# A change to a kernel

A Trainium2 kernel in Tile. Each change is traced through the code before it is run; then its result is given, and at the end why.

## The inputs

The reference program's inputs, by name, type and shape:

~~~text
L0_attn_input_tensor: float32 [8, 512, 256]
L0_attn_ln_gamma: float32 [256]
L0_attn_ln_beta: float32 [256]
L0_attn_W_in: float32 [256, 1160]
L0_attn_b_in: float32 [1160]
L0_attn_A_log: float32 [8]
L0_attn_D_skip: float32 [8]
L0_attn_dt_bias: float32 [8]
L0_attn_W_out: float32 [512, 256]
L0_attn_b_out: float32 [256]
L0_ffn_Wq: float32 [256, 256]
L0_ffn_bq: float32 [256]
L0_ffn_Wk: float32 [256, 256]
L0_ffn_bk: float32 [256]
L0_ffn_Wv: float32 [256, 256]
L0_ffn_bv: float32 [256]
L0_ffn_Wo: float32 [256, 256]
L0_ffn_bo: float32 [256]
L0_ffn_router_w: float32 [256, 1]
L0_ffn_router_b: float32 [1]
L0_ffn_W1: float32 [4, 256, 1024]
L0_ffn_b1: float32 [4, 1024]
L0_ffn_W2: float32 [4, 1024, 256]
L0_ffn_b2: float32 [4, 256]
L0_ffn_ln1_g: float32 [256]
L0_ffn_ln1_b: float32 [256]
L0_ffn_ln2_g: float32 [256]
L0_ffn_ln2_b: float32 [256]
~~~

## The kernel

This version passes the check below. Parts that the changes do not touch are left out, as marked.

~~~python
from contextlib import ExitStack
import concourse.bass as bass
import concourse.tile as tile
from concourse import mybir
from concourse.masks import make_identity, make_upper_triangular, make_lower_triangular
from concourse._compat import with_exitstack
F32 = mybir.dt.float32
FR = mybir.dt.float32r
BF = mybir.dt.bfloat16
I32 = mybir.dt.int32
AF = mybir.ActivationFunctionType
ALU = mybir.AluOpType
AX = mybir.AxisListType
P = 128
DM = 256
KD = DM // P
BATCH = 8
SEQ = 512
NC = SEQ // P
INNER = 512
STATE = 64
MH = 8
MHD = INNER // MH
PROJ = 2 * INNER + 2 * STATE + MH
AH = 16
AD = DM // AH
SLOT = 32
NG = AH * SLOT // P
GH = P // SLOT
NE = 4
DFF = 1024
NF = DFF // P
EPS = 1e-5
R_GAM = 0
R_BET = 2
R_BQ = 4
R_BK = 6
R_BV = 8
R_BIN = 10
R_ALL = 19
@with_exitstack
def mamba_attention_experts(ctx: ExitStack, tc: tile.TileContext, x, ln_g, ln_b, W_in, b_in, A_log, D_skip, dt_bias, W_out,
                            b_out, Wq, bq, Wk, bk, Wv, bv, Wo, bo, router_w, router_b, W1, b1, W2, b2, ln1_g, ln1_b, ln2_g,
                            ln2_b, out):
    nc = tc.nc
    PSUM = bass.MemoryType.PSUM
    cp = ctx.enter_context(tc.tile_pool(name="const", bufs=1))
    small = ctx.enter_context(tc.tile_pool(name="small", bufs=3))
    def const(shape, name, dtype=F32, pool=cp):
        return pool.tile(shape, dtype, tag=name, name=name)
    xv = x.rearrange("b (c p) d -> b p c d", p=P)
    ov = out.rearrange("b (c p) d -> b p c d", p=P)
    orow = out.rearrange("b s d -> (b s) d")
    NT = BATCH * NC + NE - 1
    ystack = ExitStack()
    yp = ystack.enter_context(tc.tile_pool(name="ypool", bufs=1, side="right"))
    Y = [const([P, NC, DM + 1], f"y{b}", pool=yp) for b in range(BATCH)]
    KEY = const([P, BATCH * NC], "KEY")
    ROW = const([P, BATCH * NC], "ROW", I32)
    TE, TE1, TE2, TE3 = (const([1, NT], f"TE{i}", I32) for i in range(4))
    drs = ctx.enter_context(tc.tile_pool(name="d_sorted", bufs=1, space=bass.MemoryType.DRAM))
    SX = drs.tile([NT * P, DM + 1], F32, tag="SX", name="SX")
    def Yx(b):
        return Y[b][:, :, 0:DM]
    ident = const([P, P], "ident")
    make_identity(nc, ident)
    mhalf = const([P, NC], "mhalf")
    nc.gpsimd.memset(mhalf, -0.5)
    col = const([P, R_ALL], "col")
    def bcast(vec, n, name, pool=cp):
        t = const([P, n], name, pool=pool)
        nc.scalar.dma_start(out=t, in_=vec.partition_broadcast(P))
        return t
    g1_bc = bcast(ln1_g, DM, "g1_bc")
    b1_bc = bcast(ln1_b, DM, "b1_bc")
    g2_bc = bcast(ln2_g, DM, "g2_bc")
    rb_bc = bcast(router_b, 1, "rb_bc")
    rw_bc = bcast(router_w.rearrange("d o -> (d o)"), DM, "rw_bc")
    def over_tiles(t):
        return t[:, None, :].to_broadcast([P, NC, DM])
    def moments(src, tag):
        st = small.tile([P, NC, 6], F32, tag="bn_st", name=f"st_{tag}")
        mv = small.tile([P, NC, 2], F32, tag="bn_mv", name=f"mv_{tag}")
        for c in range(NC):
            nc.vector.bn_stats(st[:, c, :], src[:, c, :])
            nc.vector.bn_aggr(mv[:, c, :], st[:, c, :])
        ve = small.tile([P, NC], F32, tag="bn_ve", name=f"ve_{tag}")
        nc.vector.tensor_scalar(ve, mv[:, :, 1], EPS, None, ALU.add)
        rstd = small.tile([P, NC], F32, tag="bn_rs", name=f"rs_{tag}")
        nc.gpsimd.tensor_tensor(rstd, ve, mhalf, ALU.pow)
        return mv, rstd
    def normalize(dst, src, tag):
        mv, rstd = moments(src, tag)
        for c in range(NC):
            nc.vector.tensor_scalar(dst[:, c, :], src[:, c, :], mv[:, c, 0:1], rstd[:, c : c + 1], ALU.subtract, ALU.mult)
    MV = const([P, BATCH, NC, 2], "MV")
# ... lines 97 to 130 stand in the diff
                    r, h, l = raw[:, k, us], hi[:, k, us], lo[:, k, us]
                    if by_head:
                        r = r.rearrange("p (h e) -> p h e", e=AD)
                        h, l = (t.rearrange("p (e h) -> p h e", e=AD) for t in (h, l))
# ... lines 135 to 170 stand in the diff
            nc.vector.scalar_tensor_tensor(dtl[:, k, :], dtw[:, k, :], g, dth[:, k, :], ALU.mult, ALU.subtract)
        SQ = [[const([P, 8, SEQ], f"sq{i}{hf}", BF, pool=wp) for hf in range(2)] for i in range(2)]
        SK = [[const([P, 8, SEQ], f"sk{i}{hf}", BF, pool=wp) for hf in range(2)] for i in range(2)]
        for i in range(2):
            for hf in range(2):
# ... lines 176 to 182 stand in the diff
        for b in range(BATCH):
            nc.gpsimd.iota(Y[b][:, :, DM : DM + 1].bitcast(I32), pattern=[[P, NC], [1, 1]], base=b * SEQ, channel_multiplier=1)
        Vw = [const([P, NC, AH, SLOT], f"Vw{i}", pool=wp) for i in range(2)]
        for v in Vw:
            nc.gpsimd.memset(v, 1.0)
# ... lines 188 to 195 stand in the diff
                    nc.vector.bn_aggr(MV[:, b, c, :], bn[:, c, :])
                ve = small.tile([P, NC], F32, tag="bn_ve", name=f"ve_x{b}")
                nc.vector.tensor_scalar(ve, MV[:, b, :, 1], EPS, None, ALU.add)
                nc.gpsimd.tensor_tensor(RS[:, b, :], ve, mhalf, ALU.pow)
                v2 = small.tile([P, NC], F32, tag="bn_v2", name=f"v2_{b}")
                nc.vector.tensor_tensor(v2, RS[:, b, :], RS[:, b, :], ALU.mult)
                nc.vector.tensor_tensor(v2, v2, MV[:, b, :, 1], ALU.mult)
                nc.vector.tensor_scalar(v2, v2, EPS, None, ALU.add)
# ... lines 204 to 210 stand in the diff
                ps = bank(ps_m, f"ps_t{b}_{k}")
                for c in range(NC):
                    nc.tensor.transpose(ps[:, c * P : (c + 1) * P], Y[b][:, c, k * P : (k + 1) * P], ident)
                hi, lo = st["x"][k]
                nc.scalar.copy(hi, ps)
                nc.vector.tensor_tensor(lo, ps, hi, ALU.subtract)
                if k == KD - 1:
                    nc.gpsimd.tensor_tensor(Yx(b), Yx(b), over_tiles(bo_bc), ALU.add)
            def project(i, hf):
                wh, wl = (Wq2, Wk2)[i]
                ps = bank(ps_m, f"ps_p{b}_{i}_{hf}")
                n = 0
                for k in range(KD):
                    for w, x in ((wh, 0), (wl, 0), (wh, 1)):
# ... lines 225 to 232 stand in the diff
                nc.gpsimd.tensor_tensor(parts[:, 2, :], rest, parts[:, 1, :], ALU.subtract)
                nc.sync.dma_start(out=st["D"][i][:, hf * P : (hf + 1) * P, :].rearrange("x p n -> p x n"), in_=parts)
            def values(cc):
                ps = bank(ps_m, f"ps_v{b}_{cc}")
                for c in range(2):
                    cs = slice((2 * cc + c) * P, (2 * cc + c + 1) * P)
                    n = 0
                    for k in range(KD):
                        for x, w in ((0, 0), (0, 1), (1, 0)):
                            nc.tensor.matmul(ps[:, c * DM : (c + 1) * DM], st["x"][k][x][:, cs], Wv2[w][:, k, :], start=n == 0, stop=n == 3 * KD - 1)
                            n += 1
                nc.scalar.copy(Vw[b % 2][:, 2 * cc : 2 * cc + 2, :, 0:AD], ps.rearrange("p (c h e) -> p c h e", c=2, e=AD))
            def steps():
                ps = bank(ps_m, f"ps_dt{b}")
                for c in range(NC):
                    n = 0
                    for k in range(KD):
                        for x, w in ((0, dth), (0, dtl), (1, dth)):
                            nc.tensor.matmul(ps[:, c * MH : (c + 1) * MH], st["x"][k][x][:, c * P : (c + 1) * P], w[:, k, :],
                                             start=n == 0, stop=n == 3 * KD - 1)
                            n += 1
                d = DTL[:, b * NC : (b + 1) * NC, :]
                nc.vector.tensor_tensor(d, ps[:, 0 : NC * MH].rearrange("p (c h) -> p c h", h=MH),
                                        R2[:, b, :, None].to_broadcast([P, NC, MH]), ALU.mult)
                nc.vector.tensor_tensor(d, d, dtb[:, None, :].to_broadcast([P, NC, MH]), ALU.add)
            def spread(i, hf):
                S = (SQ, SK)[i][b % 2][hf]
                D = st["D"][i][:, hf * P : (hf + 1) * P, :].rearrange("x (e h) n -> x e (h n)", e=AD)
# ... lines 261 to 263 left out
                else:
                    for r, n, x in ((0, 3, 0), (3, 2, 1), (5, 1, 2)):
                        src = D[x : x + 1].to_broadcast([n, AD, 8 * SEQ]) if n > 1 else D[x]
                        nc.sync.dma_start(out=S[16 * r : 16 * (r + n), :, :].rearrange("p h n -> p (h n)"), in_=src)
            return {"norm": norm, "turn": turn, "project": project, "values": values, "steps": steps, "spread": spread}
        def maxima(b):
            mx = [two.tile([P, NC, 8], F32, tag=f"mx{hf}", name=f"mx{b}_{hf}") for hf in range(2)]
            def unit(n):
                h, c = n // 4, n % 4
                ps = bank(ps_a, f"sa{b}_{n}")
                nc.tensor.matmul(ps, SQ[b % 2][h // 8][0:96, h % 8, c * P : (c + 1) * P], SK[b % 2][h // 8][0:96, h % 8, :],
                                 start=True, stop=True)
                nc.vector.tensor_reduce(mx[h // 8][:, c, h % 8 : h % 8 + 1], ps, AX.X, ALU.max, negate=True)
            def finish(hf):
                mp = two.tile([P, NC, 3, 8], BF, tag="mp", name=f"mp{b}_{hf}")
                rest = two.tile([P, NC, 8], F32, tag="mr", name=f"mr{b}_{hf}")
                nc.vector.tensor_copy(mp[:, :, 0, :], mx[hf])
                nc.vector.tensor_tensor(rest, mx[hf], mp[:, :, 0, :], ALU.subtract)
                nc.vector.tensor_copy(mp[:, :, 1, :], rest)
                nc.vector.tensor_tensor(mp[:, :, 2, :], rest, mp[:, :, 1, :], ALU.subtract)
                ps = ps_m.tile([P, 2, 512], BF, tag="bank", name=f"ps_mx{b}_{hf}")
                for c in range(NC):
                    nc.tensor.transpose(ps[0:24, 0, c * P : (c + 1) * P], mp[:, c, :, :].rearrange("p x h -> p (x h)"), identb)
                mt = two.tile([24, SEQ], BF, tag="mt", name=f"mt{b}_{hf}")
                nc.scalar.copy(mt, ps[0:24, 0, :])
                nc.sync.dma_start(out=SQ[b % 2][hf][96:99, :, :], in_=mt)
            return unit, finish
        def outputs(b):
            st = {"N": dr.tile([GH, 2, AD, NG, SEQ], F32, tag="N", name=f"N{b}"), "R": dr.tile([AH, SEQ], F32, tag="R", name=f"R{b}")}
            def scores(g, c):
                ee = three.tile([P, GH, SEQ], F32, tag="ee", name=f"ee{b}_{g}_{c}")
                steps = []
                for j in range(GH):
                    def one_head(j=j):
                        h = 4 * g + j
                        ps = bank(ps_b, f"sb{b}_{g}_{c}_{j}")
                        nc.tensor.matmul(ps, SK[b % 2][h // 8][0:99, h % 8, c * P : (c + 1) * P], SQ[b % 2][h // 8][0:99, h % 8, :],
                                         start=True, stop=True)
                        nc.scalar.activation(ee[:, j, :], ps, AF.Exp)
                    steps.append(one_head)
                return ee, steps
            def av(g, c, ee):
                if c == 0:
                    st["acc"] = bank(ps_v, f"ps_av{b}_{g}")
                acc = st["acc"]
                for j in range(GH):
                    nc.tensor.matmul(acc[j * SLOT : (j + 1) * SLOT, :], Vw[b % 2][:, c, 4 * g + j, :], ee[:, j, :],
                                     start=c == 0, stop=c == NC - 1)
                if c == NC - 1:
                    U = two.tile([P, SEQ], F32, tag="U", name=f"U{b}_{g}")
                    nc.scalar.copy(U, acc)
                    nc.sync.dma_start(out=st["N"].rearrange("j s e g n -> (j s e) g n")[:, g, :], in_=U)
            def divide():
                N, R = st["N"], st["R"]
                st["a"] = one.tile([P, KD, SEQ], F32, tag="at", name=f"at{b}")
                for s in range(2):
                    nc.sync.dma_start(out=st["a"][64 * s : 64 * s + 64, :, :], in_=N[:, 0, :, 2 * s : 2 * s + 2, :])
                den = two.tile([P, 64], F32, tag="den", name=f"den{b}")
                nc.sync.dma_start(out=den, in_=N[:, 1, 0, :, :].rearrange("j g (x n) -> j g x n", x=8))
                nc.vector.reciprocal(den, den)
                nc.sync.dma_start(out=R.rearrange("h (x n) -> (h x) n", x=8), in_=den)
                rb = one.tile([P, KD, SEQ], F32, tag="rb", name=f"rb{b}")
                for s in range(2):
                    for j in range(GH):
                        nc.sync.dma_start(out=rb[64 * s + 16 * j : 64 * s + 16 * j + 16, :, :],
                                          in_=R[4 * j + 2 * s : 4 * j + 2 * s + 2, :].partition_broadcast(16))
                for k in range(KD):
                    nc.gpsimd.tensor_tensor(st["a"][:, k, :], st["a"][:, k, :], rb[:, k, :], ALU.mult)
            def out_proj(cc):
                ps = bank(ps_m, f"ps_wo{b}_{cc}")
                for c in range(2):
                    cs = slice((2 * cc + c) * P, (2 * cc + c + 1) * P)
                    for k in range(KD):
                        nc.tensor.matmul(ps[:, c * DM : (c + 1) * DM], st["a"][:, k, cs], Wo_sb[:, k, :], start=k == 0, stop=k == KD - 1)
                y = Yx(b)[:, 2 * cc : 2 * cc + 2, :]
                nc.vector.tensor_tensor(y, y, ps.rearrange("p (c d) -> p c d", c=2), ALU.add)
            def norm():
# ... lines 341 to 428 stand in the diff
        key = KEY
        nc.vector.tensor_scalar(key, key, rb_bc[:, 0:1], None, ALU.add)
        ki, kf, up = rt([P, N], "ki", I32), rt([P, N], "kf"), rt([P, N], "up")
        nc.vector.tensor_copy(ki, key)
        nc.vector.tensor_copy(kf, ki)
        nc.vector.tensor_tensor(up, kf, key, ALU.is_gt)
        nc.vector.tensor_tensor(kf, kf, up, ALU.subtract)
        nc.vector.tensor_copy(ki, kf)
        nc.vector.tensor_scalar(ki, ki, NE - 1, None, ALU.bitwise_and)
        nc.vector.tensor_copy(kf, ki)
        oh = rt([P, NE, N], "oh")
        for e in range(NE):
            nc.vector.tensor_scalar(oh[:, e, :], kf, float(e), None, ALU.is_equal)
        below = rt([P, P], "below")
        make_upper_triangular(nc, below, val=1.0, diag=False)
        ones = rt([P, P], "ones")
        nc.gpsimd.memset(ones, 1.0)
        ps = ps_r.tile([P, 2 * P], F32, tag="rank", name="ps_rank")
# ... lines 447 to 453 left out
        for i in range(5):
            d, nxt = 1 << i, sums[i % 2]
            nc.vector.tensor_copy(nxt[:, :, 0:d], cur[:, :, 0:d])
            nc.vector.tensor_tensor(nxt[:, :, d:N], cur[:, :, d:N], cur[:, :, 0 : N - d], ALU.add)
            cur = nxt
        ti, tf, base = rt([P, NE], "ti", I32), rt([P, NE], "tf"), rt([P, NE + 1], "base")
        nc.vector.tensor_scalar(tf, cur[:, :, N - 1], float(P - 1), None, ALU.add)
# ... lines 461 to 464 left out
        for e in range(NE):
            nc.vector.tensor_tensor(base[:, e + 1 : e + 2], base[:, e : e + 1], tf[:, e : e + 1], ALU.add)
        row = rt([P, NE, N], "row")
        nc.vector.tensor_tensor(row, cur, count, ALU.subtract)
        nc.vector.tensor_tensor(row, row, ps[:, 0:P].rearrange("p (e t) -> p e t", e=NE), ALU.add)
        nc.vector.scalar_tensor_tensor(row, base[:, 0:NE, None].to_broadcast([P, NE, N]), float(P), row, ALU.mult, ALU.add)
        nc.vector.tensor_tensor(row, row, oh, ALU.mult)
        rowf = rt([P, N], "rowf")
        nc.vector.tensor_tensor(row[:, 0:2, :], row[:, 0:2, :], row[:, 2:4, :], ALU.add)
        nc.vector.tensor_tensor(rowf, row[:, 0, :], row[:, 1, :], ALU.add)
        nc.vector.tensor_copy(ROW, rowf)
        it, te, ge = rt([1, NT], "it"), rt([1, NT], "te"), rt([1, NT], "ge")
        nc.gpsimd.iota(TE, pattern=[[1, NT]], base=0, channel_multiplier=0)
        nc.vector.tensor_copy(it, TE)
        nc.vector.tensor_scalar(te, it, base[0:1, 1:2], None, ALU.is_ge)
        for e in (2, 3):
            nc.vector.tensor_scalar(ge, it, base[0:1, e : e + 1], None, ALU.is_ge)
            nc.vector.tensor_tensor(te, te, ge, ALU.add)
        nc.vector.tensor_copy(TE, te)
        nc.vector.tensor_scalar(TE2, te, float(DM), None, ALU.mult)
        nc.vector.tensor_scalar(TE1, te, float(DFF), None, ALU.mult)
        nc.vector.tensor_scalar(TE3, te, float(DFF * KD), None, ALU.mult)
        for b in range(BATCH):
            for c in range(NC):
                t = b * NC + c
# ... lines 490 to 549 stand in the diff
        NW = PROJ - MH
        NTL = NW // P
        raw = const([P, KD, NW], "W_raw", pool=one)
        nc.sync.dma_start(out=raw, in_=W_in.rearrange("(k p) n -> p k n", p=P)[:, :, 0:NW])
        W_out_sb = const([P, INNER // P, DM], "W_out_sb", pool=wp)
        nc.sync.dma_start(out=W_out_sb, in_=W_out.rearrange("(k p) n -> p k n", p=P))
# ... lines 556 to 562 stand in the diff
            nc.vector.scalar_tensor_tensor(Wl[:, k, :], raw[:, k, :], g, Wh[:, k, :], ALU.mult, ALU.subtract)
        ps = bank(ps_mm, "ps_bias")
        for t in range(NTL):
            for k in range(KD):
                nc.tensor.matmul(ps[:, t : t + 1], raw[:, k, t * P : (t + 1) * P], col[:, R_BET + k : R_BET + k + 1],
                                 start=k == 0, stop=k == KD - 1)
        bias = const([P, NTL], "bias", pool=wp)
        nc.vector.tensor_tensor(bias, ps[:, 0:NTL], col[:, R_BIN : R_BIN + NTL], ALU.add)
        TN = BATCH * NC
        mean, r1 = MV.rearrange("p b c t -> p (b c) t")[:, :, 0], RS.rearrange("p b c -> p (b c)")
        r12, s1, s2 = (const([P, TN], s, pool=wp) for s in ("r12", "s1", "s2"))
        nc.vector.tensor_tensor(r12, r1, R2.rearrange("p b c -> p (b c)"), ALU.mult)
        nc.vector.tensor_scalar(s1, r1, 1.0, None, ALU.add)
        nc.vector.tensor_tensor(s2, r1, mean, ALU.mult)
        KE = 82
        neg = const([64, 64], "neg", pool=one)
        make_lower_triangular(nc, neg, val=-1e30, diag=False)
        d16 = const([P, MH], "d16", pool=one)
        nc.vector.tensor_tensor(d16, ident[:, 64:72], ident[:, 72:80], ALU.add)
        ER = [const([P, MH, 64], f"ER{i}", FR, pool=wp) for i in range(6)]
        sel = const([P, 1], "sel", pool=one)
        nc.vector.tensor_tensor(sel, ident[:, 80:81], ident[:, 81:82], ALU.add)
        LE = [const([P, NC, 2, P], f"LE{i}", FR, pool=wp) for i in range(2)]
        SL = [const([P, NC, 2, STATE], f"SL{i}", pool=wp) for i in range(2)]
        for t in ER:
            nc.vector.tensor_copy(t[64:128], d16[64:128, :, None].to_broadcast([64, MH, 64]))
            nc.vector.tensor_copy(t[0:64], neg[:, None, :].to_broadcast([64, MH, 64]))
        for t in LE:
            nc.vector.tensor_copy(t.rearrange("p c u s -> p (c u s)"), sel.to_broadcast([P, NC * 2 * P]))
            for c in range(NC):
                nc.vector.tensor_copy(t[0:64, c, 0, 0:64], ident[0:64, 0:64])
                nc.vector.tensor_copy(t[0:64, c, 1, 64:128], ident[0:64, 0:64])
        for t in SL:
            for c in range(NC):
                nc.gpsimd.tensor_copy(t[64:128, c, 0, :], ident[64:128, 64:128])
                nc.gpsimd.tensor_copy(t[0:64, c, 1, :], ident[0:64, 0:64])
        D_bc = bcast(D_skip, MH, "D_bc", one)
        dcol = const([P, 4], "dcol", pool=wp)
        for u in range(2):
            nc.vector.tensor_copy(dcol[64 * u : 64 * u + 64, :], D_bc[64 * u : 64 * u + 64, u::2])
        st = {b: {} for b in range(BATCH)}
        def load(b):
            s = st[b]
            xt = two.tile([P, NC, DM], F32, tag="x", name=f"x{b}")
            nc.sync.dma_start(out=xt, in_=xv[b])
            s["xh"] = one.tile([P, NC, DM], F32, tag="xh", name=f"xh{b}")
            s["xr"] = two.tile([P, NC, DM], F32, tag="xr", name=f"xr{b}")
            for c in range(NC):
                t = b * NC + c
                nc.vector.tensor_scalar(s["xh"][:, c, :], xt[:, c, :], mean[:, t : t + 1], r12[:, t : t + 1], ALU.subtract, ALU.mult)
                nc.vector.tensor_scalar(s["xr"][:, c, :], xt[:, c, :], s1[:, t : t + 1], s2[:, t : t + 1], ALU.mult, ALU.subtract)
            nc.gpsimd.tensor_tensor(s["xr"], s["xr"], over_tiles(ob_bc), ALU.add)
            src = DLOG[1].rearrange("x (t h) s -> x h t s", h=MH)[:, :, b * NC : (b + 1) * NC, :]
            for x in range(2):
                for u in range(2):
                    us = slice(64 * u, 64 * u + 64)
                    nc.sync.dma_start(out=LE[b % 2][64 + 8 * x : 72 + 8 * x, :, u, us].bitcast(F32), in_=src[x, :, :, us])
        def turn(b, k):
            s = st[b]
            ps = bank(ps_mm, f"ps_u{b}_{k}")
            for c in range(NC):
                nc.tensor.transpose(ps[:, c * P : (c + 1) * P], s["xh"][:, c, k * P : (k + 1) * P], ident)
            hi, lo = (one.tile([P, SEQ], FR, tag=f"u{i}{k}", name=f"u{i}{k}_{b}") for i in "hl")
            nc.scalar.copy(hi, ps)
            nc.vector.tensor_tensor(lo, ps, hi, ALU.subtract)
            s["u", k] = hi, lo
        def project(b, t):
            s = st[b]
            ps = bank(ps_mm, f"ps_p{b}_{t}")
            i = 0
            for k in range(KD):
                hi, lo = s["u", k]
                for w, u in ((Wh, hi), (Wl, hi), (Wh, lo)):
# ... lines 636 to 638 left out
            if t < 4:
                if t == 0:
                    s["z"] = two.tile([P, 4, SEQ], F32, tag="z", name=f"z{b}")
                nc.scalar.activation(s["z"][:, t, :], ps, AF.Identity, bias=bc)
            elif t < 8:
                if t == 4:
                    s["xs"] = two.tile([P, 4, SEQ], F32, tag="xs", name=f"xs{b}")
# ... lines 646 to 660 left out
        def xtok(b, c):
# ... lines 662 to 669 left out
            s["xd", c] = two.tile([P, 4, P], F32, tag="xd", name=f"xd{b}_{c}")
            nc.gpsimd.tensor_tensor(s["xd", c], s["xs"][:, :, c * P : (c + 1) * P],
                                    dcol[:, :, None].to_broadcast([P, 4, P]), ALU.mult)
        cnt = [0]
        def decay(b, i):
# ... lines 675 to 692 left out
        def step(b, i):
# ... lines 694 to 696 left out
            xh, mm, ed = s["XH", i], s["m", i], s["ed", i]
# ... lines 698 to 750 left out
    with ExitStack() as p2:
        wp = p2.enter_context(tc.tile_pool(name="w2", bufs=1, reuse_waits='tile'))
        two = p2.enter_context(tc.tile_pool(name="e_two", bufs=2, reuse_waits='tile'))
        three = p2.enter_context(tc.tile_pool(name="e_three", bufs=3, reuse_waits='tile'))
        ps_h = p2.enter_context(tc.tile_pool(name="ps_h", bufs=3, reuse_waits='tile', space=PSUM))
        ps_y = p2.enter_context(tc.tile_pool(name="ps_y", bufs=2, reuse_waits='tile', space=PSUM))
        ps_t = p2.enter_context(tc.tile_pool(name="ps_t", bufs=3, reuse_waits='tile', space=PSUM))
        def bank(pool, name):
            return pool.tile([P, 512], F32, tag="bank", name=name)
        def split_weights(name, view, rows):
            hi = const([P, NE, rows * (DFF * KD // rows)], f"{name}_h", FR, pool=wp)
            lo = const([P, NE, rows * (DFF * KD // rows)], f"{name}_l", FR, pool=wp)
            for e in range(NE):
                raw = two.tile([P, DFF * KD], F32, tag="raw", name=f"{name}_raw{e}")
# ... lines 765 to 776 left out
        def load(t):
# ... lines 778 to 782 left out
            xh = two.tile([P, DM], FR, tag="xh", name=f"xh{t}")
            xl = two.tile([P, DM], FR, tag="xl", name=f"xl{t}")
# ... lines 785 to 801 left out
        def turn(t, h):
            hh = two.tile([P, DFF], FR, tag="hh", name=f"hh{t}")
            hl = two.tile([P, DFF], FR, tag="hl", name=f"hl{t}")
# ... lines 805 to 813 left out
        def second(t, xs, hh, hl, off):
# ... lines 815 to 825 left out
            st = small.tile([P, 6], F32, tag="e_st", name=f"st_e{t}")
# ... lines 827 to 837 left out
        xs, xh, xl = load(0)
        h, off = first(0, xs, xh, xl)
        for t in range(NT):
            if t + 1 < NT:
                nxt = load(t + 1)
            hh, hl = turn(t, h)
# ... lines 844 to 853 left out
def kernel(**inputs):
# ... lines 855 to 858 left out
    arrays, args = {}, []
    for name in _INS:
        a = _np.ascontiguousarray(inputs[name])
        arrays[f"in_{name}_dram"] = a
        args.append(nc.dram_tensor(f"in_{name}_dram", a.shape, mybir.dt.from_np(a.dtype), kind="ExternalInput").ap())
    for i, (shape, dtype) in enumerate(_OUTS):
        dt = mybir.dt.from_np(_np.dtype(dtype))
        args.append(nc.dram_tensor(f"out_{i}_dram", shape, dt, kind="ExternalOutput").ap())
# ... lines 867 to 871 left out
~~~

## The check

Each version is built for the chip and then run in the instruction-level simulator with its race detector on. The run must end, and the outputs must be finite and agree with the reference within bounds. A version can fail by a data race, a semaphore race, a deadlock, NaN or inf, wrong values, a read of memory that it has not written, or a refusal by the build. The simulator fills memory that was never written with NaN and refuses most reads of bytes that still belong to an earlier tile. Tile gives a tile its slot at its first write; tiles of one tag take their slots in the order in which the code first writes them, while other ready work may be reordered; a deadlock over slots is found when the kernel is built.

## Change 1, to the kernel above

~~~diff
--- before.py
+++ after.py
@@ -97,34 +97,34 @@
     RS = const([P, BATCH, NC], "RS")
     R2 = const([P, BATCH, NC], "R2")
     DTL = const([P, BATCH * NC, MH], "DTL")
+    DLOG = [drs.tile([2, BATCH * NC * MH, P], F32, tag=f"DLOG{i}", name=f"DLOG{i}") for i in range(2)]
     with ExitStack() as p1:
-        wp = p1.enter_context(tc.tile_pool(name="aw", bufs=1))
+        ew = p1.enter_context(tc.tile_pool(name="a_ew", bufs=1))
+        eone = p1.enter_context(tc.tile_pool(name="a_eone", bufs=1))
+        etwo = p1.enter_context(tc.tile_pool(name="a_etwo", bufs=2))
+        wp = p1.enter_context(tc.tile_pool(name="a_w", bufs=1))
         one = p1.enter_context(tc.tile_pool(name="a_one", bufs=1))
         two = p1.enter_context(tc.tile_pool(name="a_two", bufs=2))
         three = p1.enter_context(tc.tile_pool(name="a_three", bufs=3))
         dr = p1.enter_context(tc.tile_pool(name="a_dram", bufs=2, space=bass.MemoryType.DRAM))
-        ps_a = p1.enter_context(tc.tile_pool(name="ps_a", bufs=2, space=PSUM))
+        ps_a = p1.enter_context(tc.tile_pool(name="ps_a", bufs=3, space=PSUM))
         ps_b = p1.enter_context(tc.tile_pool(name="ps_b", bufs=2, space=PSUM))
-        ps_v = p1.enter_context(tc.tile_pool(name="ps_v", bufs=2, space=PSUM))
+        ps_v = p1.enter_context(tc.tile_pool(name="ps_v", bufs=1, space=PSUM))
         ps_m = p1.enter_context(tc.tile_pool(name="ps_m", bufs=2, space=PSUM))
         def bank(pool, name):
             return pool.tile([P, 512], F32, tag="bank", name=name)
-        rows = two.tile([R_ALL, P], F32, tag="k1", name="rows")
-        nc.gpsimd.memset(rows, 0.0)
-        nc.scalar.dma_start(out=rows[R_GAM : R_GAM + KD, :], in_=ln_g.rearrange("(k p) -> k p", p=P))
-        nc.scalar.dma_start(out=rows[R_BET : R_BET + KD, :], in_=ln_b.rearrange("(k p) -> k p", p=P))
-        nc.scalar.dma_start(out=rows[R_BIN : R_BIN + PROJ // P, :], in_=b_in[0 : PROJ - MH].rearrange("(k p) -> k p", p=P))
-        for r0, vec in ((R_BQ, bq), (R_BK, bk)):
-            for k in range(KD):
-                nc.scalar.dma_start(out=rows[r0 + k : r0 + k + 1, :],
-                                    in_=vec[k * P : (k + 1) * P].rearrange("(h e) -> e h", e=AD))
-        nc.scalar.dma_start(out=rows[R_BV : R_BV + KD, :].rearrange("k (s x) -> k s x", s=2),
-                            in_=bv.rearrange("(s k x) -> k s x", s=2, k=KD))
-        def split_weight(w, name, scale=1.0, by_head=False):
-            raw = two.tile([P, KD, DM], F32, tag="raw", name=f"raw_{name}")
+        def load_x(b):
+            t = etwo.tile([P, NC, DM], F32, tag="x", name=f"x{b}")
+            nc.sync.dma_start(out=t, in_=xv[b])
+            return t
+        first_x = load_x(0)
+        def raw_weight(w, name):
+            raw = etwo.tile([P, KD, DM], F32, tag="raw", name=f"raw_{name}")
             nc.sync.dma_start(out=raw, in_=w.rearrange("(k p) n -> p k n", p=P))
-            hi = const([P, KD, DM], f"{name}_h", FR, pool=wp)
-            lo = const([P, KD, DM], f"{name}_l", FR, pool=wp)
+            return raw
+        def split_weight(raw, name, scale=1.0, by_head=False):
+            hi = const([P, KD, DM], f"{name}_h", FR, pool=ew)
+            lo = const([P, KD, DM], f"{name}_l", FR, pool=ew)
             for k in range(KD):
                 for u in range(2):
                     us = slice(u * P, (u + 1) * P)
@@ -135,36 +135,48 @@
                     nc.scalar.activation(h, r, AF.Copy, scale=scale)
                     nc.vector.scalar_tensor_tensor(l, r, scale, h, ALU.mult, ALU.subtract)
             return hi, lo
-        Wq2 = split_weight(Wq, "Wq", AD**-0.5, True)
-        Wk2 = split_weight(Wk, "Wk", 1.0, True)
-        Wv2 = split_weight(Wv, "Wv")
+        raw_q, raw_k = raw_weight(Wq, "Wq"), raw_weight(Wk, "Wk")
+        rows = const([R_ALL, P], "rows", pool=ew)
+        for r0, vec in ((R_BQ, bq), (R_BK, bk)):
+            for k in range(KD):
+                nc.scalar.dma_start(out=rows[r0 + k : r0 + k + 1, :],
+                                    in_=vec[k * P : (k + 1) * P].rearrange("(h e) -> e h", e=AD))
+        nc.scalar.dma_start(out=rows[R_GAM : R_GAM + KD, :], in_=ln_g.rearrange("(k p) -> k p", p=P))
+        nc.scalar.dma_start(out=rows[R_BET : R_BET + KD, :], in_=ln_b.rearrange("(k p) -> k p", p=P))
+        nc.scalar.dma_start(out=rows[R_BIN : R_BIN + PROJ // P, :], in_=b_in[0 : PROJ - MH].rearrange("(k p) -> k p", p=P))
+        nc.scalar.dma_start(out=rows[R_BV : R_BV + KD, :].rearrange("k (s x) -> k s x", s=2),
+                            in_=bv.rearrange("(s k x) -> k s x", s=2, k=KD))
+        ps = bank(ps_m, "ps_col")
+        nc.tensor.transpose(ps[:, 0:R_ALL], rows, ident[0:R_ALL, 0:R_ALL])
+        nc.vector.tensor_copy(col, ps[:, 0:R_ALL])
+        nc.vector.tensor_scalar(col[:, R_BQ : R_BQ + KD], col[:, R_BQ : R_BQ + KD], AD**-0.5, None, ALU.mult)
+        Wq2 = split_weight(raw_q, "Wq", AD**-0.5, True)
+        Wk2 = split_weight(raw_k, "Wk", 1.0, True)
+        Wv2 = split_weight(raw_weight(Wv, "Wv"), "Wv")
         Wo_sb = const([P, KD, DM], "Wo_sb", pool=wp)
         Wo_v = Wo.rearrange("(s k j e) n -> s j e k n", s=2, k=KD, j=GH)
         for s in range(2):
             nc.sync.dma_start(out=Wo_sb[64 * s : 64 * s + 64, :, :], in_=Wo_v[s])
         bo_bc = bcast(bo, DM, "bo_bc", wp)
-        dtw = const([P, KD, MH], "dtw", pool=wp)
+        dtw = const([P, KD, MH], "dtw", pool=ew)
         nc.sync.dma_start(out=dtw, in_=W_in.rearrange("(k p) n -> p k n", p=P)[:, :, PROJ - MH : PROJ])
-        dtb = bcast(b_in[PROJ - MH : PROJ], MH, "dtb", wp)
-        dtb2 = bcast(dt_bias, MH, "dtb2", wp)
-        ps = bank(ps_m, "ps_col")
-        nc.tensor.transpose(ps[:, 0:R_ALL], rows, ident[0:R_ALL, 0:R_ALL])
-        nc.vector.tensor_copy(col, ps[:, 0:R_ALL])
-        nc.vector.tensor_scalar(col[:, R_BQ : R_BQ + KD], col[:, R_BQ : R_BQ + KD], AD**-0.5, None, ALU.mult)
-        bvr = two.tile([P, KD, P], F32, tag="raw", name="bvr")
+        dtb = bcast(b_in[PROJ - MH : PROJ], MH, "dtb", ew)
+        dtb2 = bcast(dt_bias, MH, "dtb2", ew)
+        A_bc = bcast(A_log, MH, "A_bc", ew)
+        bvr = etwo.tile([P, KD, P], F32, tag="raw", name="bvr")
         nc.vector.tensor_copy(bvr, col[:, R_BV : R_BV + KD, None].to_broadcast([P, KD, P]))
         ps = bank(ps_m, "ps_bo")
         for k in range(KD):
             nc.tensor.matmul(ps[:, 0:DM], bvr[:, k, :], Wo_sb[:, k, :], start=k == 0, stop=k == KD - 1)
         nc.vector.tensor_tensor(bo_bc, bo_bc, ps[:, 0:DM], ALU.add)
-        dtr = two.tile([P, KD, P], F32, tag="raw", name="dtr")
+        dtr = etwo.tile([P, KD, P], F32, tag="raw", name="dtr")
         nc.vector.tensor_copy(dtr, col[:, R_BET : R_BET + KD, None].to_broadcast([P, KD, P]))
         ps = bank(ps_m, "ps_dtb")
         for k in range(KD):
             nc.tensor.matmul(ps[:, 0:MH], dtr[:, k, :], dtw[:, k, :], start=k == 0, stop=k == KD - 1)
         nc.vector.tensor_tensor(dtb, dtb, dtb2, ALU.add)
         nc.vector.tensor_tensor(dtb, dtb, ps[:, 0:MH], ALU.add)
-        dth, dtl = (const([P, KD, MH], f"dt{s}", FR, pool=wp) for s in "hl")
+        dth, dtl = (const([P, KD, MH], f"dt{s}", FR, pool=ew) for s in "hl")
         for k in range(KD):
             g = col[:, R_GAM + k : R_GAM + k + 1]
             nc.scalar.activation(dth[:, k, :], dtw[:, k, :], AF.Copy, scale=g)
@@ -176,7 +188,7 @@
                 nc.gpsimd.memset(SK[i][hf][96:128, :, :], 1.0)
         identb = const([P, P], "identb", BF, pool=wp)
         nc.vector.tensor_copy(identb, ident)
-        zrow = const([P, DM + 1], "zrow", pool=wp)
+        zrow = etwo.tile([P, DM + 1], F32, tag="raw", name="zrow")
         nc.gpsimd.memset(zrow, 0.0)
         nc.gpsimd.memset(zrow[:, DM : DM + 1].bitcast(I32), 1 << 20)
         nc.sync.dma_start(out=SX.rearrange("(t p) d -> p t d", p=P), in_=zrow[:, None, :].to_broadcast([P, NT, DM + 1]))
@@ -188,8 +200,7 @@
         def prepare(b):
             st = {}
             def norm():
-                x = two.tile([P, NC, DM], F32, tag="x", name=f"x{b}")
-                nc.sync.dma_start(out=x, in_=xv[b])
+                x = load_x(b) if b else first_x
                 bn = small.tile([P, NC, 6], F32, tag="bn_st", name=f"st_x{b}")
                 for c in range(NC):
                     nc.vector.bn_stats(bn[:, c, :], x[:, c, :])
@@ -204,7 +215,7 @@
                 nc.gpsimd.tensor_tensor(R2[:, b, :], v2, mhalf, ALU.pow)
                 for c in range(NC):
                     nc.vector.tensor_scalar(Yx(b)[:, c, :], x[:, c, :], MV[:, b, c, 0:1], RS[:, b, c : c + 1], ALU.subtract, ALU.mult)
-                st["x"] = [(one.tile([P, SEQ], FR, tag=f"xh{k}", name=f"xh{b}_{k}"), one.tile([P, SEQ], FR, tag=f"xl{k}", name=f"xl{b}_{k}"))
+                st["x"] = [(eone.tile([P, SEQ], FR, tag=f"xh{k}", name=f"xh{b}_{k}"), eone.tile([P, SEQ], FR, tag=f"xl{k}", name=f"xl{b}_{k}"))
                            for k in range(KD)]
                 st["D"] = [dr.tile([3, DM, SEQ], BF, tag=f"D{i}", name=f"D{b}_{i}") for i in range(2)]
             def turn(k):
@@ -225,8 +236,8 @@
                         nc.tensor.matmul(ps, w[:, k, hf * P : (hf + 1) * P], st["x"][k][x], start=n == 0, stop=n == 3 * KD - 1)
                         n += 1
                 r = (R_BQ, R_BK)[i] + hf
-                parts = two.tile([P, 3, SEQ], BF, tag="qp", name=f"qp{b}_{i}_{hf}")
-                rest = two.tile([P, SEQ], F32, tag="qr", name=f"qr{b}_{i}_{hf}")
+                parts = etwo.tile([P, 3, SEQ], BF, tag="qp", name=f"qp{b}_{i}_{hf}")
+                rest = etwo.tile([P, SEQ], F32, tag="qr", name=f"qr{b}_{i}_{hf}")
                 nc.scalar.activation(parts[:, 0, :], ps, AF.Identity, bias=col[:, r : r + 1])
                 nc.vector.scalar_tensor_tensor(rest, ps, col[:, r : r + 1], parts[:, 0, :], ALU.add, ALU.subtract)
                 nc.scalar.copy(parts[:, 1, :], rest)
@@ -341,88 +352,110 @@
                 normalize(Yx(b), Yx(b), f"a{b}")
                 nc.gpsimd.tensor_tensor(Yx(b), Yx(b), over_tiles(g1_bc), ALU.mult)
                 nc.gpsimd.tensor_tensor(Yx(b), Yx(b), over_tiles(b1_bc), ALU.add)
-                prod = two.tile([P, DM], F32, tag="raw", name=f"prod{b}")
+                prod = one.tile([P, DM], F32, tag="prod", name=f"prod{b}")
                 for c in range(NC):
                     nc.vector.scalar_tensor_tensor(prod, Yx(b)[:, c, :], 1.0, rw_bc, ALU.mult, ALU.mult,
                                                    accum_out=KEY[:, b * NC + c : b * NC + c + 1])
             return {"scores": scores, "av": av, "divide": divide, "out_proj": out_proj, "norm": norm}
-        def run_prepare(b, which):
-            p = PREP[b]
-            if which == 0:
-                p["norm"]()
-            elif which in (1, 2):
-                p["turn"](which - 1)
-            elif which in (3, 4, 5, 6):
-                i, hf = ((0, 0), (1, 0), (0, 1), (1, 1))[which - 3]
-                p["project"](i, hf)
-            elif which in (7, 8):
-                p["values"](which - 7)
-                if which == 8:
-                    p["steps"]()
-            elif which in (9, 10):
+        def decays():
+            TM = BATCH * NC * MH
+            nc.scalar.activation(A_bc, A_bc, AF.Exp)
+            nc.vector.tensor_scalar(A_bc, A_bc, -1.0, None, ALU.mult)
+            triU = etwo.tile([P, P], F32, tag="raw", name="triU")
+            make_upper_triangular(nc, triU, val=1.0, diag=True)
+            nc.gpsimd.memset(triU[0:64, 64:128], 0.0)
+            xd = DTL.rearrange("p t h -> p (t h)")
+            pair = [etwo.tile([P, NC, TM], F32, tag="x", name=f"decay{i}") for i in range(2)]
+            n, e, u, d = (pair[0][:, i, :] for i in range(4))
+            m, ln, a = (pair[1][:, i, :] for i in range(3))
+            nc.vector.scalar_tensor_tensor(n, xd, -1.0, xd, ALU.mult, ALU.min)
+            nc.scalar.activation(e, n, AF.Exp)
+            nc.vector.tensor_scalar(u, e, 1.0, None, ALU.add)
+            nc.vector.tensor_scalar(d, u, -1.0, None, ALU.add)
+            nc.vector.tensor_scalar(m, d, 0.0, None, ALU.is_equal)
+            nc.scalar.activation(ln, u, AF.Ln)
+            nc.vector.tensor_tensor(ln, ln, m, ALU.add)
+            nc.vector.tensor_tensor(d, d, m, ALU.add)
+            nc.vector.reciprocal(d, d)
+            nc.vector.tensor_tensor(ln, ln, d, ALU.mult)
+            nc.vector.tensor_tensor(ln, ln, e, ALU.mult)
+            nc.vector.scalar_tensor_tensor(u, xd, 0.0, ln, ALU.max, ALU.add)
+            nc.vector.tensor_tensor(a.rearrange("p (t h) -> p t h", h=MH), u.rearrange("p (t h) -> p t h", h=MH),
+                                    A_bc[:, None, :].to_broadcast([P, BATCH * NC, MH]), ALU.mult)
+            nc.vector.tensor_scalar(u, u, 1e-38, None, ALU.max)
+            nc.scalar.activation(ln, u, AF.Ln)
+            parts = [etwo.tile([P, 2, 2, P], FR, tag="qp", name=f"dpart{i}") for i in range(2)]
+            for g in range(2):
+                gs = slice(g * P, (g + 1) * P)
+                ps = bank(ps_m, f"ps_d{g}")
+                nc.tensor.matmul(ps[:, 0:P], a[:, gs], triU, start=True, stop=True)
+                nc.tensor.transpose(ps[:, P : 2 * P], ln[:, gs], ident)
+                own = etwo.tile([P, 2, P], F32, tag="qr", name=f"own{g}")
+                nc.vector.tensor_copy(own[:, 0, :], ps[:, 0:P])
+                nc.vector.tensor_tensor(own[:, 1, :], ps[:, P : 2 * P], own[:, 0, :], ALU.subtract)
                 for i in range(2):
-                    p["spread"](i, which - 9)
-        PREP = {b: prepare(b) for b in range(BATCH)}
-        OUTP = {}
-        for which in range(11):
-            run_prepare(0, which)
-        for which in range(7):
-            run_prepare(1, which)
-        unit, finish = maxima(0)
-        for n in range(64):
-            unit(n)
-            if n == 31:
-                finish(0)
-        finish(1)
-        for which in range(9, 11):
-            run_prepare(1, which)
-        for which in range(7, 9):
-            run_prepare(1, which)
+                    nc.scalar.copy(parts[i][:, 0, g, :], own[:, i, :])
+                    nc.vector.tensor_tensor(parts[i][:, 1, g, :], own[:, i, :], parts[i][:, 0, g, :], ALU.subtract)
+            for i in range(2):
+                for x in range(2):
+                    nc.sync.dma_start(out=DLOG[i][x].rearrange("(g r) t -> r g t", g=2), in_=parts[i][:, x, :, :].bitcast(F32))
+        made = {}
+        def part(make, b):
+            if (make, b) not in made:
+                made[make, b] = make(b)
+            return made[make, b]
+        NGR = BATCH * NG
+        LAG = 3
+        todo = {}
+        def at(s, f, *args):
+            todo.setdefault(max(s, -LAG), []).append(lambda: f(*args))
         for b in range(BATCH):
-            o = OUTP[b] = outputs(b)
-            unit, finish = maxima(b + 1) if b + 1 < BATCH else (None, None)
-            todo = {}
-            if b + 2 < BATCH:
-                for which in range(7):
-                    todo.setdefault(1 + which, []).append(lambda w=which: run_prepare(b + 2, w))
-                todo.setdefault(8, []).append(lambda: run_prepare(b + 2, 9))
-                todo.setdefault(16, []).append(lambda: run_prepare(b + 2, 10))
-                for w in (7, 8):
-                    todo.setdefault(16, []).append(lambda w=w: run_prepare(b + 2, w))
-            if b:
-                po = OUTP[b - 1]
-                todo.setdefault(0, []).append(po["divide"])
-                todo.setdefault(9, []).append(lambda: po["out_proj"](0))
-                todo.setdefault(10, []).append(lambda: po["out_proj"](1))
-                todo.setdefault(11, []).append(po["norm"])
-            prev = None
-            for i in range(16):
-                for f in todo.get(i, []):
-                    f()
-                g, c = i // 4, i % 4
-                ee, steps = o["scores"](g, c)
+            s0 = NG * b
+            p, o = ({n: (lambda *a, m=m, b=b, n=n: part(m, b)[n](*a)) for n in names} for m, names in (
+                (prepare, ("norm", "turn", "project", "values", "steps", "spread")), (outputs, ("divide", "out_proj", "norm"))))
+            at(s0 - 8, p["norm"])
+            at(s0 - 8, p["turn"], 0)
+            at(s0 - 8, p["turn"], 1)
+            at(s0 - 7, p["project"], 0, 0)
+            at(s0 - 7, p["project"], 1, 0)
+            at(s0 - 6, p["spread"], 0, 0)
+            at(s0 - 6, p["spread"], 1, 0)
+            at(s0 - 6, p["project"], 0, 1)
+            at(s0 - 6, p["project"], 1, 1)
+            at(s0 - 4, p["values"], 0)
+            at(s0 - 4, p["spread"], 0, 1)
+            at(s0 - 4, p["spread"], 1, 1)
+            at(s0 - 4, p["values"], 1)
+            at(s0 - 4, p["steps"])
+            if b == BATCH - 1:
+                at(s0 - 3, decays)
+            at(s0 + 4, o["divide"])
+            at(s0 + 5, o["out_proj"], 0)
+            at(s0 + 6, o["out_proj"], 1)
+            at(s0 + 6, o["norm"])
+        prev = None
+        for s in range(-LAG, NGR + 3):
+            for f in todo.get(s, []):
+                f()
+            ag = s + LAG
+            for c in range(NC):
+                if 0 <= s < NGR:
+                    ee, steps = part(outputs, s // NG)["scores"](s % NG, c)
                 for j in range(GH):
-                    steps[j]()
-                    if unit is not None:
-                        unit(4 * i + j)
+                    if 0 <= s < NGR:
+                        steps[j]()
+                    if ag < NGR:
+                        part(maxima, ag // NG)[0](16 * (ag % NG) + 4 * c + j)
                 if prev is not None:
-                    o["av"](*prev)
-                prev = (g, c, ee)
-                if unit is not None and i == 7:
-                    finish(0)
-            o["av"](*prev)
-            if unit is not None:
-                finish(1)
-            for f in todo.get(16, []):
-                f()
-        o = OUTP[BATCH - 1]
-        o["divide"]()
-        o["out_proj"](0)
-        o["out_proj"](1)
-        o["norm"]()
+                    part(outputs, prev[0])["av"](*prev[1:])
+                    prev = None
+                if 0 <= s < NGR:
+                    prev = (s // NG, s % NG, c, ee)
+            if ag < NGR and ag % 2:
+                part(maxima, ag // NG)[1]((ag % NG) // 2)
     with ExitStack() as pr:
-        rp = pr.enter_context(tc.tile_pool(name="route", bufs=1))
-        ps_r = pr.enter_context(tc.tile_pool(name="ps_r", bufs=1, space=PSUM))
+        rp = pr.enter_context(tc.tile_pool(name="route", bufs=1, side="right", reuse_waits="tile"))
+        ps_r = pr.enter_context(tc.tile_pool(name="ps_r", bufs=1, space=PSUM, side="right", reuse_waits="tile"))
         N = BATCH * NC
         def rt(shape, name, dtype=F32):
             return const(shape, f"r_{name}", dtype, pool=rp)
@@ -490,60 +523,12 @@
                 nc.gpsimd.indirect_dma_start(out=SX[:, :], out_offset=bass.IndirectOffsetOnAxis(ap=ROW[:, t : t + 1], axis=0),
                                              in_=Y[b][:, c, :], in_offset=None)
     ystack.close()
-    drl = ctx.enter_context(tc.tile_pool(name="d_decay", bufs=1, space=bass.MemoryType.DRAM))
-    DLOG = [drl.tile([2, BATCH * NC * MH, P], F32, tag=f"DLOG{i}", name=f"DLOG{i}") for i in range(2)]
-    with ExitStack() as pd:
-        dp = pd.enter_context(tc.tile_pool(name="decay", bufs=1, reuse_waits="tile"))
-        ps_d = pd.enter_context(tc.tile_pool(name="ps_d", bufs=2, space=PSUM, reuse_waits="tile"))
-        TM = BATCH * NC * MH
-        def dtile(name, dtype=F32, shape=None):
-            return const(shape or [P, TM], f"d_{name}", dtype, pool=dp)
-        A_bc = bcast(A_log, MH, "A_bc", dp)
-        nc.scalar.activation(A_bc, A_bc, AF.Exp)
-        nc.vector.tensor_scalar(A_bc, A_bc, -1.0, None, ALU.mult)
-        triU = dtile("triU", shape=[P, P])
-        make_upper_triangular(nc, triU, val=1.0, diag=True)
-        nc.gpsimd.memset(triU[0:64, 64:128], 0.0)
-        xd = DTL.rearrange("p t h -> p (t h)")
-        n, e, u, d, m, ln = (dtile(s) for s in ("n", "e", "u", "d", "m", "ln"))
-        nc.vector.scalar_tensor_tensor(n, xd, -1.0, xd, ALU.mult, ALU.min)
-        nc.scalar.activation(e, n, AF.Exp)
-        nc.vector.tensor_scalar(u, e, 1.0, None, ALU.add)
-        nc.vector.tensor_scalar(d, u, -1.0, None, ALU.add)
-        nc.vector.tensor_scalar(m, d, 0.0, None, ALU.is_equal)
-        nc.scalar.activation(ln, u, AF.Ln)
-        nc.vector.tensor_tensor(ln, ln, m, ALU.add)
-        nc.vector.tensor_tensor(d, d, m, ALU.add)
-        nc.vector.reciprocal(d, d)
-        nc.vector.tensor_tensor(ln, ln, d, ALU.mult)
-        nc.vector.tensor_tensor(ln, ln, e, ALU.mult)
-        nc.vector.scalar_tensor_tensor(u, xd, 0.0, ln, ALU.max, ALU.add)
-        a = dtile("a")
-        nc.vector.tensor_tensor(a.rearrange("p (t h) -> p t h", h=MH), u.rearrange("p (t h) -> p t h", h=MH),
-                                A_bc[:, None, :].to_broadcast([P, BATCH * NC, MH]), ALU.mult)
-        nc.vector.tensor_scalar(u, u, 1e-38, None, ALU.max)
-        nc.scalar.activation(ln, u, AF.Ln)
-        parts = [dtile(f"part{i}", FR, [P, 2, 2, P]) for i in range(2)]
-        for g in range(2):
-            gs = slice(g * P, (g + 1) * P)
-            ps = ps_d.tile([P, 2, P], F32, tag="d", name=f"ps_d{g}")
-            nc.tensor.matmul(ps[:, 0, :], a[:, gs], triU, start=True, stop=True)
-            nc.tensor.transpose(ps[:, 1, :], ln[:, gs], ident)
-            own = dtile(f"own{g}", shape=[P, 2, P])
-            nc.vector.tensor_copy(own[:, 0, :], ps[:, 0, :])
-            nc.vector.tensor_tensor(own[:, 1, :], ps[:, 1, :], own[:, 0, :], ALU.subtract)
-            for i in range(2):
-                nc.scalar.copy(parts[i][:, 0, g, :], own[:, i, :])
-                nc.vector.tensor_tensor(parts[i][:, 1, g, :], own[:, i, :], parts[i][:, 0, g, :], ALU.subtract)
-        for i in range(2):
-            for x in range(2):
-                nc.sync.dma_start(out=DLOG[i][x].rearrange("(g r) t -> r g t", g=2), in_=parts[i][:, x, :, :].bitcast(F32))
     with ExitStack() as p1:
         def sb(name, bufs):
             return p1.enter_context(tc.tile_pool(name=name, bufs=bufs, reuse_waits="tile"))
         def psum(name, bufs):
             return p1.enter_context(tc.tile_pool(name=name, bufs=bufs, space=PSUM, reuse_waits="tile"))
-        wp, one, two, three, five = sb("b_w", 1), sb("b_one", 1), sb("b_two", 2), sb("b_three", 3), sb("b_five", 5)
+        ew, one, wp, two, three, five = sb("b_ew", 1), sb("b_one", 1), sb("b_w", 1), sb("b_two", 2), sb("b_three", 3), sb("b_five", 5)
         ps_mm, ps_e, ps_g, ps_y, ps_s = psum("ps_mm", 3), psum("ps_e", 2), psum("ps_g", 1), psum("ps_y", 1), psum("ps_s", 1)
         def bank(pool, name):
             return pool.tile([P, 512], F32, tag="bank", name=name)
@@ -556,7 +541,7 @@
         ob_bc = bcast(b_out, DM, "ob_bc", wp)
         l2_bc = bcast(ln2_b, DM, "l2_bc", one)
         nc.vector.tensor_tensor(ob_bc, ob_bc, l2_bc, ALU.add)
-        Wh, Wl = (const([P, KD, NW], f"W_in_{s}", FR, pool=wp) for s in "hl")
+        Wh, Wl = (const([P, KD, NW], f"W_in_{s}", FR, pool=ew) for s in "hl")
         for k in range(KD):
             g = col[:, R_GAM + k : R_GAM + k + 1]
             nc.scalar.activation(Wh[:, k, :], raw[:, k, :], AF.Copy, scale=g)
~~~

### Trace

1. The diff, hunk by hunk.
- Hunk 1: `DLOG` is allocated from `drs` earlier. New pools `ew`, `eone`, `etwo` (bufs 2). PSUM: `ps_a` 2→3, `ps_v` 2→1. New `load_x` (tag "x" in `etwo`) with `first_x` loaded at once. `raw_weight` is split off. The memset of `rows` goes.
- Hunk 2: `raw_q`, `raw_k` are loaded first; `rows` becomes a const in `ew`; the `col` transpose moves up; `dtw`, `dtb`, `dtb2`, `A_bc`, `dth`, `dtl` go to `ew`; `bvr`, `dtr` go to `etwo` tag "raw".
- Hunk 3: `zrow` joins tag "raw".
- Hunks 4 to 6: `x` via `load_x`; `xh`/`xl` in `eone`; `qp`/`qr` in `etwo`.
- Hunk 7: `prod` gets its own tag; `decays()` moves into phase 1 on tags "raw", "x", "qp", "qr" and `ps_m`; the schedule is rewritten on steps `s` with `LAG = 3`; `rp`, `ps_r` get `side="right"`, `reuse_waits="tile"`.
- Hunk 8: the old decay block and its pools go.
- Hunks 9, 10: pool `b_ew` holds `Wh`, `Wl`.

2. PSUM banks: 3 + 2 + 1 + 2 = 8, the same total as 2 + 2 + 2 + 2. It fits.

3. Is `rows` fully written without the memset? Rows 0-1 gamma, 2-3 beta, 4-5 bq, 6-7 bk, 8-9 bv, and `R_BIN : R_BIN + PROJ // P` with PROJ = 1024 + 128 + 8 = 1160, 1160 // 128 = 9, gives rows 10-18. All 19 rows have 128 columns written before the transpose.

4. Tag "raw", two slots, write order `raw_q`, `raw_k`, `raw_v`, `bvr`, `dtr`, `zrow`, `triU`. `raw_v` waits for the readers of `raw_q`, which are in `split_weight(raw_q…)`, written before it. `bvr` waits for `raw_k`, `dtr` for `raw_v`, `zrow` for the `ps_bo` matmuls, `triU` for the `ps_dtb` matmuls. Every releasing reader precedes the taker, so no cycle forms. `zrow` is 1028 B, below the 2 KiB slot.

5. The schedule. NG = 16·32/128 = 4, NGR = 32, s runs −3 to 34. Scores for batch b run at s = 4b…4b+3. Maxima for batch b run at ag = 4b…4b+3, that is s = 4b−3…4b. Units `16*(ag%NG)+4c+j`: ag%4 = 0,1 cover heads 0-7 (hf 0), 2,3 cover heads 8-15 (hf 1). `finish(0)` ends s = 4b−2, `finish(1)` ends s = 4b. Scores g = 0,1 read hf 0, g = 2,3 read hf 1 at s = 4b+2, 4b+3. Both finishes come before their scores.

6. Does `spread` overwrite `SQ/SK[b%2]` while batch b−2 still needs it? Batch b−2 has base 4b−8. Its hf 0 scores run at 4b−8 and 4b−7; `spread(·,0)` of b is at 4b−6, after them. Its hf 1 scores run at 4b−6 and 4b−5; `spread(·,1)` is at 4b−4, after them. The maxima of b read hf 0 from 4b−3 and hf 1 from 4b−1, both after the spreads. `finish(0)` of b writes rows 96:99 at 4b−2, after the last b−2 read. The score buffers are consistent.

7. The first trips. Batch 0: all times clamp to −3, in append order norm, turn, project, spread, values, steps. Batch 1 (s0 = 4): norm and turn at −4 clamp to −3, project at −3, appended after batch 0's `steps`, so the single `eone` slots of `xh`/`xl` are released by earlier readers. For a middle batch, `steps` of b is at 4b−4 and `norm` of b+1 is also at 4b−4; batch b's entries were appended first. Order holds. Batch 2's `norm` is at s = 0.

8. Does `values` overwrite `Vw[b%2]` before batch b−2 has read it? `av` lags by one chunk: at each c it runs `prev`, then sets `prev = (s//NG, s%NG, c, ee)`. For batch 0, the last scores are g = 3, c = 3 at s = 3. Their `av` is left in `prev` and runs only inside the c = 0 trip of s = 4. But step 4 opens with `for f in todo.get(s, []): f()`, ahead of the c loop. Batch 2 has s0 = 8, so `at(s0 - 4, p["values"], 1)` sits at s = 4. It runs `nc.scalar.copy(Vw[b % 2][:, 2*cc : 2*cc+2, :, 0:AD], …)` with cc = 1, writing chunks 2 and 3 of `Vw[0]` with batch 2's values. The pending `av(3, 3, ee)` of batch 0 then reads `Vw[0][:, 3, 12+j, :]`, which holds batch 2's values. `Vw` is one const tile, so Tile orders the read after the write; nothing races and nothing is stale by tile ownership. The old loop ran `o["av"](*prev)` before `todo.get(16)`, where the values calls stood; that line is gone. Batches 0 to 5 take the wrong V for heads 12-15, keys 384-511.

9. Does `divide` at s0+4 meet the same lag? `at(s0 + 4, o["divide"])` for batch 0 is s = 4, appended even earlier in that list. The g = 3 slice of `N` is written only in `av` under `c == NC - 1`: `dma_start(out=st["N"]…[:, g, :], in_=U)`. That is the pending `av`, written later in the code. `divide` reads `N[:, 0, :, 2*s : 2*s+2, :]` for s = 1, covering g = 2 and 3, and `N[:, 1, 0, :, :]` over all g. So it reads g = 3 of `N0` before any write; Tile sees the later store as write-after-read and holds it behind these loads. No earlier store writes the g = 3 bytes of `N0`, so the bytes were never written. The old code put `divide` at i = 0 of the next batch, after `o["av"](*prev)`. The fault is certain for every batch.

10. How does it surface? The tile `N0` already has the g = 0…2 stores. The g = 3 bytes hold the NaN fill. The DMAs copy them into `at0` and `den0`; `reciprocal(den, den)` and the `rb` product carry NaN into `out_proj`, `Y[0]`, the norm and `KEY`. For batch 0 the fill yields NaN on the way, well before batch 2's `divide` at s = 12. Whether the simulator refuses the batch 0 DRAM load or lets the NaN pass, the Trainium skill does not say; the check states a NaN fill for never-written memory and a refusal for an earlier tile's bytes. NaN in `KEY` matters only in routing, after phase 1.

11. Does the early `divide` close a slot cycle? It needs `at`, `rb`, `den`, `R`; their previous owners are released by `out_proj` at 4b+1, 4b+2, before 4b+4. With `ps_v` at one bank, the next `acc` is first written at c = 1, after `scalar.copy(U, acc)` at c = 0. The `U` store waits on loads that do not depend on it. No cycle.

12. `decays` at s = 25, after `steps` of batch 7 at s = 24, so `DTL` is complete. `pair` takes both "x" slots after `x7` (s = 20), 4 KiB each, same size. `parts` (2 KiB) take both "qp" slots after the last project at s = 22. `own` takes "qr". In `ps_d`, the matmul and transpose both start groups with no accumulation, in disjoint columns. `n, e, u, d, m, ln, a` are each written before being read.

13. SBUF: the moves shift tiles between pools; growth is `prod` 1 KiB, `rows` 0.5 KiB, `A_bc`, less `zrow` and the "k1" slots. Small.

14. Ranking. The read of g = 3 of `N` in `divide` before its store is certain and met first, at s = 4; the `Vw` overwrite gives only wrong values later. The faulty access is itself a read of unwritten memory, which is likely refused during the run before any output is checked. A stop on NaN in batch 0 is the alternative. The forecast is a read of memory not written.

Verdict before the run: it reads memory that it has not written, or goes out of bounds (chance of passing: 2 in 100).

### Result

The version produced NaN or inf.

~~~text
NonfiniteError: N0_789 has 32768 nan elements, 50%
~~~

## Trying a fix

Steps 9 and 10 found it: `N0_789` is batch 0's `N`, and 32768 of the 65536 values in `divide`'s `s = 1` load are the `g = 3` half. The repair must run the pending `av` before `todo`, which also mends step 8's `Vw` slip.

~~~diff
--- before.py
+++ after.py
@@ -436,4 +436,7 @@
         prev = None
         for s in range(-LAG, NGR + 3):
+            if prev is not None:
+                part(outputs, prev[0])["av"](*prev[1:])
+                prev = None
             for f in todo.get(s, []):
                 f()
~~~

At step 4b + 4 the last `av` of batch b now comes first, so `g = 3` of `N` is stored before `divide` loads it, and `Vw[b % 2]` is read before batch b + 2 overwrites it. The `c = 0` trip then finds `prev` empty, so no chunk runs twice. No tile is added, and `acc` is still copied out before the next group. The remaining risk is a fault hidden behind the NaN, in `decays` or the routing pools. Chance of passing: 87 in 100.

The patched version passed the check.

The pass confirms that the version is accepted once the pending `av` precedes `todo`; it was not run on a chip, and the `Vw` part was not tested alone. The patch cures the fault. It gives up the last chunk's lag at all 32 group boundaries, though only the eight at multiples of 4 call for it. "must run the pending `av` before `todo`" is too strict for `divide`: placed a step later, at `s0 + 5`, it would also follow that `av`. Moving `values` alone a step later is no like repair: it would come after the `turn` of batch b + 1, which writes new tiles into the single `xh` and `xl` slots that `values` still has to read.

## Why change 1 failed

The rule comes from the code: `for f in todo.get(s, [])` runs ahead of the c loop, so a group's last `av`, left in `prev`, came after the `todo` entries of its next step. Before the change, `o["av"](*prev)` after the 16-trip loop protected both buffers. By the code a chip is harmed too: heads 12 to 15 would take numerators and denominators from stale DRAM (not run).

The trace in hindsight. Step 9 decided it: `divide` reads g = 3 of `N0` before the lagging `av` stores it.

Step 10 is false in "carry NaN into `out_proj`, `Y[0]`, the norm and `KEY`": the run stopped on `N0` itself. That settles the doubt step 10 left open about the batch 0 load. Step 14 leaned on the read being "refused during the run" as unwritten memory; the message names batch 0's tile and its NaN, so the stop on NaN that it ranked as "the alternative" occurred.

Step 8's `Vw` fault holds by the code; the patched version does not have it. Step 13 closed SBUF space without a sum; both runs got past the build, so the space sufficed. Step 11 is wrong that `out_proj` releases all four earlier tiles: it reads only `at`, while `rb`, `den` and `R` have their last readers inside `divide`; its finding of no cycle stands. Step 1 miscounts: the diff has nine hunks, with the pool `b_ew` in the eighth and `Wh`, `Wl` in the ninth.

To carry over. When a schedule is rewritten so that a producer lags into the next step, find the step and trip where its last store is issued. Check that every reader of what it stores there, and every overwriter of the inputs it still reads, is placed after that point in code order.
